# A change to a kernel

A Trainium2 kernel in raw Bass. Each change is traced through the code before it is run; then its result is given, and at the end why.

## The inputs

The reference program's inputs, by name, type and shape:

~~~text
x: float32 [16, 64, 256]
ctx_1024: float32 [16, 1601, 256]
L0_xattn_Wq: float32 [256, 256]
L0_xattn_bq: float32 [256]
L0_xattn_Wkv: float32 [256, 512]
L0_xattn_bkv: float32 [512]
L0_xattn_Wout: float32 [256, 256]
L0_xattn_bout: float32 [256]
L0_attn_w_qkv: float32 [256, 768]
L0_attn_w_out: float32 [256, 256]
L0_attn_b_out: float32 [256]
L0_ffn_gate_w: float32 [8, 256]
L0_ffn_w_gate: float32 [8, 256, 352]
L0_ffn_w_up: float32 [8, 256, 352]
L0_ffn_w_down: float32 [8, 352, 256]
L0_ffn_sw_gate: float32 [256, 704]
L0_ffn_sw_up: float32 [256, 704]
L0_ffn_sw_down: float32 [704, 256]
L1_xattn_W: float32 [256, 512]
L1_xattn_b: float32 [256]
L1_attn_mask: bool [4, 512]
L1_attn_W_qk: float32 [256, 1024]
L1_attn_W_v: float32 [256, 256]
L1_attn_W_out: float32 [256, 256]
L1_attn_b_out: float32 [256]
L1_attn_conv: float32 [8, 21]
L1_ffn_W1: float32 [8, 1024, 256]
L1_ffn_b1: float32 [8, 1024]
L1_ffn_W2: float32 [8, 256, 1024]
L1_ffn_b2: float32 [8, 256]
~~~

## The kernel

This version passes the check below. Parts that the changes do not touch are left out, as marked.

~~~python
import concourse.bass as bass
from concourse import mybir
from contextlib import ExitStack
f32 = mybir.dt.float32
f32r = mybir.dt.float32r
ALU = mybir.AluOpType
ACT = mybir.ActivationFunctionType
AX = mybir.AxisListType
P = 128
D = 256
CH = D // P
B, S = 16, 64
T = B * S // P
NK = 1601
NKP = NK + 1
# ... lines 16 to 20 left out
def ge(eng, sem, value):
    if isinstance(value, int) and value <= 0:
        return
    eng.wait_ge(sem, value)
RING = ("K", "V", "Q", "E", "W")
SCORES = ("mx", "st")
def xattn_phase(b, h, fill, chain, late):
    out, fill, late = [], list(fill), dict(late)
    for u in range(8):
        out.append(("mx", b, h, u))
        if fill and (u in (1, 3, 4, 6) or u >= 1 and len(fill) > 4):
            out.append(fill.pop(0))
    out += fill + chain[:2] + [("mt", b, h, 0)] + chain[2:3]
    for g in range(7):
        out.append(("st", b, h, g))
        if g == 0:
            out += chain[3:]
        if g >= 1:
            out.append(("pv", b, h, g - 1))
        out += late.get(g, [])
    return out + [("pv", b, h, 6)]
def xattn_order():
# ... lines 43 to 54 stand in the diff
CVCOLS = [(0, 800), (800, NKP)]
MXCOLS, MXN = [0, 400, 800, NK - 402], 402
DMAS_K, DMAS_Q = 12, 6
KROWS = 96 + 2 * 4
PIECE = NKP // 9
INIT_RAW, INIT_VALUES, INIT_ROWS, INIT_QUERIES, INIT_KEY_WEIGHTS = 1, 5, 7, 9, 10
TERMS = (0, 1, 0), (0, 0, 1)
def xattn_buffers(nc, ctx):
    sb = lambda n, s, d=f32: ctx.enter_context(nc.sbuf_tensor("xa_" + n, s, d))
    E = {
        "raw": sb("raw", [P, CH, NKP]),
        "KS": sb("keys", [KROWS, 8, NKP], f32r),
        "V": [sb(f"values{j}", [P, KT, VROW]) for j in range(2)],
        "wv": sb("wv", [P, CH, D]), "wk": sb("wk", [P, CH, D]),
# ... lines 69 to 75 stand in the diff
    sp.dma_start(X[:], w["x"].rearrange("(t p) n -> p t n", p=P)).then_inc(E["x_in"], 16)
    sp.dma_start(E["wk"][:], w["wk"]).then_inc(E["wk_in"], 16)
    for (lo, hi), landed in zip(CVCOLS, (E["raw_half"], E["raw_in"])):
        sp.dma_start(E["raw"][:, :, lo:min(hi, NK)], ctxT[0][:, :, lo:min(hi, NK)]).then_inc(landed, 16)
    sp.dma_start(consts[:], w["consts"]).then_inc(E["consts_in"], 16)
    sp.dma_start(E["wv"][:], w["wv"]).then_inc(E["wv_in"], 16)
    for n in ("wq", "bq", "bk", "bv", "wo"):
        sp.dma_start(E[n][:], w[n]).then_inc(E["w_in"], 16)
    sp.dma_start(E["bo"][:], w["bo"].rearrange("(a n) -> a n", a=1).to_broadcast([P, D])).then_inc(E["w_in"], 16)
def xattn_fill(nc, E):
    nc.gpsimd.memset(E["raw"][:, :, NK:NKP], 0.0).then_inc(E["init"], 1)
    for j in range(2):
        heads = E["V"][j][:, :, 0:H0 * VW].rearrange("p k (h s) -> p k h s", s=VW)
        nc.gpsimd.memset(heads[:, :, :, D0], 1.0).then_inc(E["init"], 1)
        nc.gpsimd.memset(E["V"][j][:, :, H0 * VW:VROW], 1.0).then_inc(E["init"], 1)
def xattn(nc, X, stats, lnT, consts, c, E, ln, w, csum):
    ctx = ExitStack()
    with ctx:
        sb = lambda n, s, d=f32: ctx.enter_context(nc.sbuf_tensor(n, s, d))
        sem = lambda n: ctx.enter_context(nc.semaphore(n))
        raw, KS, V, wo, bo = E["raw"], E["KS"], E["V"], E["wo"], E["bo"]
        wq, bq, bk, bvq = E["wq"], E["bq"], E["bk"], E["bv"]
        x_in, wk_in, wv_in, w_in, raw_in, init, rows_in = [E[n] for n in ("x_in", "wk_in", "wv_in", "w_in", "raw_in", "init", "rows_in")]
# ... lines 99 to 105 stand in the diff
        qtmp, qstage = sb("xa_qtmp", [P, 2, P]), sb("xa_qst", [P, 2, 2, P], f32r)
        PTN = 3
        PT = [sb(f"xa_pt{j}", [P, 2, 512]) for j in range(PTN)]
        o_sb = sb("xa_o", [P, 4, S])
        rec = sb("xa_rec", [P, 4, S])
        oN = sb("xa_on", [P, 4, P])
        mx = sb("xa_mx", [P, 4, 4])
# ... lines 113 to 116 left out
        wv = [sb(f"xa_wv{j}", [P, CH, D], f32r) for j in range(2)]
        SC = [ctx.enter_context(nc.psum_tensor(f"xa_sc{j}", [P, 2, 512], f32)) for j in range(2)]
        OP = [ctx.enter_context(nc.psum_tensor(f"xa_op{j}", [P, 512], f32)) for j in range(2)]
# ... lines 120 to 126 stand in the diff
        khi, klo = sem("xa_khi"), sem("xa_klo")
        kst_in = [sem(f"xa_kst_in{h}") for h in range(2)]
        q_in = [sem(f"xa_q_in{j}") for j in range(2)]
        sc_full = {k: sem(f"xa_{k}_full") for k in SCORES}
        mx_done, nm_done, mt_full, mrow = sem("xa_mx_done"), sem("xa_nm_done"), sem("xa_mt_full"), sem("xa_mrow")
        ex_done, pv_done, o_ev = sem("xa_ex_done"), sem("xa_pv_done"), sem("xa_o_ev")
        rec_done, on_done = sem("xa_rec_done"), sem("xa_on_done")
        stats_done = sem("xa_stats")
        qch = sem("xa_qch")
        order = xattn_order()
        ordinal, users = {}, {}
        for step in order:
# ... lines 139 to 147 left out
        def bank_before(step):
            users_ = users[RING if step[0] in RING else SCORES]
            n = users_.index(step)
# ... lines 151 to 156 stand in the diff
            def queries(t, j):
                for r in range(3):
                    for e in range(2):
                        sp.dma_start(QS[j][32 * r + 16 * e:32 * r + 16 * e + 16, :, e * S:(e + 1) * S].bitcast(f32),
# ... lines 161 to 170 stand in the diff
                        src.unsqueeze(1).to_broadcast([rows.stop - rows.start, 9 * (hi - lo), PIECE]))
# ... lines 172 to 187 stand in the diff
                    sp.wait_ge(sc_full["st"], nth(*step))
                    keys(b + 1, h)
                if k == "Q":
                    sp.wait_ge(init, INIT_QUERIES)
                    sp.wait_ge(free["Q"], nth(*step))
                    if b:
                        sp.wait_ge(sc_full["st"], nth("st", 2 * b - 2, 1, 6))
                    queries(b, 0)
                if (k, h, u) == ("mx", 0, 7) and b % 2 == 0:
                    if b:
                        sp.wait_ge(sc_full["st"], nth("st", b - 1, 1, 6))
                    queries(b // 2, 1)
        @block.gpsimd
        def _(pool):
            xattn_fill(nc, E)
            nc.gpsimd.memset(rec[0:8], 0.0).then_inc(init, 1)
            nc.gpsimd.memset(o_sb[0:8], 1.0).then_inc(init, 1)
            for j in range(2):
                nc.gpsimd.memset(QS[j][0:96].bitcast(f32), 0.0).then_inc(init, 1)
            pool.wait_ge(w_hi, 1)
            nc.gpsimd.tensor_tensor(wk[1][:], E["wk"][:], wk[0][:].bitcast(f32), ALU.subtract).then_inc(init, 1)
            for step in order:
# ... lines 210 to 216 stand in the diff
                    pool.wait_ge(hi_done, nth(*step) * 2)
                    lo, hi = CVCOLS[u]
                    nc.gpsimd.tensor_tensor(ctx_lo[:, :, lo:hi], raw[:, :, lo:hi],
                                            ctx_hi[:, :, lo:hi].bitcast(f32), ALU.subtract).then_inc(lo_done, 1)
                if k == "K":
                    lo, hi = KCOLS[u]
                    pool.wait_ge(khi, nth(*step))
                    nc.gpsimd.tensor_tensor(kstage[h][1][:, lo:hi], kraw[u % 2][:, 0:hi - lo],
                                            kstage[h][0][:, lo:hi].bitcast(f32), ALU.subtract).then_inc(klo, 1)
                if k == "E":
# ... lines 227 to 229 left out
                    nc.gpsimd.tensor_tensor(o_sb[:], o_sb[:], rec[:], ALU.mult).then_inc(on_done, 1)
                    pool.wait_ge(on_done, 2 * nth(*step) - 1)
                    nc.gpsimd.tensor_tensor(oN[:, :, (b % 2) * S:(b % 2 + 1) * S], o_sb[:],
                                            bvq[:].unsqueeze(2).to_broadcast([P, 4, S]), ALU.add).then_inc(on_done, 1)
        @block.scalar
        def _(act):
            act.wait_ge(wk_in, 16)
            nc.scalar.activation(wk[0][:], E["wk"][:], ACT.Copy).then_inc(w_hi, 1)
            act.wait_ge(var_done, 1)
            nc.scalar.activation(std[:], var[:], ACT.Sqrt).then_inc(std_done, 1)
            act.wait_ge(init, INIT_RAW)
            for (lo, hi), landed in zip(CVCOLS, (E["raw_half"], raw_in)):
                act.wait_ge(landed, 16)
                for ch in range(CH):
# ... lines 244 to 261 stand in the diff
                                         ACT.Identity, bias=bk[:, h:h + 1]).then_inc(free["K"], 1)
                    act.wait_ge(free["K"], nth(*step))
                    nc.scalar.activation(kstage[h][0][:, lo:hi], kr[:, 0:hi - lo], ACT.Copy).then_inc(khi, 1)
                elif k == "V":
# ... lines 266 to 270 left out
                    if u == 0 and b == 0:
                        act.wait_ge(init, INIT_VALUES)
                    vdst = V[b % 2][0:rows, 2 * u:2 * u + nt, 0:H0 * VW].rearrange("p k (h s) -> p k h s", s=VW)[:, :, :, 0:D0]
                    vsrc = PJ[bank(step)][0:rows, 0:nt * D].rearrange("p (k h s) -> p k h s", k=nt, s=D0)
                    for kk in range(nt):
                        ins = nc.scalar.activation(vdst[:, kk], vsrc[:, kk], ACT.Copy)
                    ins.then_inc(free["V"], 1)
                elif k == "st":
# ... lines 279 to 282 left out
                    nc.scalar.activation(PT[ptslot(step)][0:rows, 0:nt], SC[bank(step)][0:rows, 0:nt],
                                         ACT.Exp, scale=float(D0) ** -0.5).then_inc(ex_done, 1)
        @block.vector
        def _(dve):
            dve.wait_ge(x_in, 16)
            for t in range(T):
                nc.vector.bn_stats(stats[:, t], X[:, t]).then_inc(stat, 1)
            for t in range(T):
                dve.wait_ge(stat, t + 1)
                nc.vector.bn_aggr(mv[:, t], stats[:, t]).then_inc(stat, 1)
            dve.wait_ge(stat, 2 * T)
            nc.vector.tensor_scalar(var[:], mv[:, :, 1], 1e-5, None, ALU.add).then_inc(var_done, 1)
# ... lines 295 to 310 stand in the diff
                    if b == 0:
                        dve.wait_ge(init, INIT_RAW)
                    else:
                        dve.wait_ge(full["K"], nth("K", b - 1, 1, 2 * u + 1))
                        if u == 1:
                            dve.wait_ge(full["V"], nth("V", b - 1, 0, 6))
                        for ch in range(CH):
                            nc.vector.tensor_copy(ctx_hi[:, ch, lo:hi], raw[:, ch, lo:hi]).then_inc(hi_done, 1)
                    for ch in range(CH):
                        nc.vector.tensor_reduce(csum[:, ch, u, b:b + 1], raw[:, ch, lo:hi], AX.X, ALU.add).then_inc(csum_done, 1)
                elif k == "mx":
                    dve.wait_ge(sc_full["mx"], nth(*step))
                    if u == 0:
                        ge(dve, nm_done, nth("mt", b, h, 0) * 3 - 3)
                    nc.vector.tensor_reduce(mx[:, u // 2, 2 * (u % 2):2 * (u % 2) + 2],
                                            SC[bank(step)][:, :, 0:MXN], AX.X, ALU.max).then_inc(mx_done, 1)
                    if u == 7:
                        n0 = nth("mt", b, h, 0)
                        dve.wait_ge(mx_done, nth(*step))
                        nc.vector.tensor_reduce(nmx[:], mx[:], AX.X, ALU.max, negate=True).then_inc(nm_done, 1)
                        ge(dve, mt_full, n0 - 1)
                        dve.wait_ge(nm_done, n0 * 3 - 2)
                        nc.vector.tensor_copy(nm[:, :, 0], nmx[:]).then_inc(nm_done, 1)
                        dve.wait_ge(nm_done, n0 * 3 - 1)
                        nc.vector.tensor_tensor(nm[:, :, 1], nmx[:], nm[:, :, 0].bitcast(f32), ALU.subtract).then_inc(nm_done, 1)
                elif k == "mt":
                    dve.wait_ge(mt_full, nth(*step))
                    nc.vector.tensor_copy(QS[b % 2][96:KROWS, h::2, :],
# ... lines 339 to 344 stand in the diff
                    dve.wait_ge(qch, q0 * 2 - 1)
                    for j in range(2):
                        ge(dve, q_in[j], 16 * DMAS_Q * (q0 - 1))
                    nc.vector.tensor_copy(qstage[:, 0], qtmp[:]).then_inc(qch, 1)
                    dve.wait_ge(qch, q0 * 2)
                    nc.vector.tensor_tensor(qstage[:, 1], qtmp[:], qstage[:, 0].bitcast(f32), ALU.subtract).then_inc(free["Q"], 1)
                elif k == "E":
# ... lines 352 to 354 left out
                elif k == "W":
                    dve.wait_ge(full["W"], nth(*step))
                    dve.wait_ge(bo_added, T)
# ... lines 358 to 362 left out
                elif k == "pv" and u == 6:
                    dve.wait_ge(pv_done, nth(*step))
                    ge(dve, on_done, 2 * b)
                    nc.vector.tensor_copy(o_sb[:, 2 * h:2 * h + 2], OP[h][:, 0:2 * S].rearrange("p (a n) -> p a n", a=2)).then_inc(o_ev, 1)
        @block.tensor
# ... lines 368 to 380 stand in the diff
                    todo += [(l[0], r[0]), (l[0], r[1]), (l[1], r[0])]
                for n_, (l, r) in enumerate(todo):
                    last = mm(out, l, r, start=n_ == 0, stop=n_ == len(todo) - 1)
                return last
            def wait_bank(step):
# ... lines 386 to 389 left out
                pe.wait_ge({"mx": mx_done, "st": ex_done, "E": rec_done}.get(kind) or free[kind], nth(*before))
            for step in order:
                k, b, h, u = step
                if k in RING or k in SCORES:
# ... lines 394 to 401 stand in the diff
                    hs = slice(h * P, (h + 1) * P)
                    split_product(dst[:, 0:hi - lo], [(wk[0][:, ch, hs], wk[1][:, ch, hs]) for ch in range(CH)],
                                  [(ctx_hi[:, ch, lo:hi], ctx_lo[:, ch, lo:hi]) for ch in range(CH)]).then_inc(full["K"], 1)
                elif k == "V":
                    if (b, u) == (0, 0):
                        pe.wait_ge(wv_lo, 1)
                    for kk in range(2 if u < 6 else 1):
                        kt = 2 * u + kk
                        rows = P if kt < KT - 1 else KLAST
                        cs = slice(kt * P, kt * P + rows)
                        last = split_product(dst[0:rows, kk * D:(kk + 1) * D], [(ctx_hi[:, ch, cs], ctx_lo[:, ch, cs]) for ch in range(CH)],
                                             [(wv[0][:, ch, :], wv[1][:, ch, :]) for ch in range(CH)])
                    last.then_inc(full["V"], 1)
# ... lines 415 to 422 stand in the diff
                                      start=ch == 0, stop=ch == CH - 1)
                    last.then_inc(full["Q"], 1)
                elif k == "E":
                    pe.wait_ge(o_ev, nth(*step) * 2)
                    mm(dst[:, 0:4 * S], c["spread"][:], o_sb[:].rearrange("p a n -> p (a n)"), start=True, stop=True).then_inc(full["E"], 1)
                elif k == "W":
                    if u == 0:
                        pe.wait_ge(on_done, 2 * nth("E", 2 * b + 1, 0, 0))
                    for q in range(4):
# ... lines 432 to 439 stand in the diff
                    for kk in range(2):
                        lo = MXCOLS[2 * (u % 2) + kk]
                        last = mm(SC[bank(step)][:, kk, 0:MXN], QS[b % 2][0:96, pr, :], KS[0:96, pr, lo:lo + MXN], start=True, stop=True)
                    last.then_inc(sc_full["mx"], 1)
                elif k == "mt":
                    pe.wait_ge(nm_done, nth(*step) * 3)
                    ge(pe, o_ev, nth(*step) - 2)
                    mm(OP[h][96:KROWS, 0:P], nm[:].rearrange("p a r -> p (a r)").bitcast(f32), c["ident"][:],
                       start=True, stop=True, tile_position=(0, 96)).then_inc(mt_full, 1)
                elif k == "st":
                    if u == 0:
                        pe.wait_ge(rows_in, 16 * 5)
# ... lines 452 to 459 left out
                elif k == "pv":
# ... lines 461 to 472 left out
def stage_weights(nc, ctx, tag, sources, **shapes):
    W = {n: ctx.enter_context(nc.sbuf_tensor(f"{tag}_w_{n}", s, f32)) for n, s in shapes.items()}
    w_in = ctx.enter_context(nc.semaphore(f"{tag}_w_in"))
    return W, w_in, [(W[n][:], sources[n], w_in) for n in shapes]
LN_SEMS = ("stat", "var", "std", "norm", "tr", "ev_dve", "ev_act")
def layer_norm(nc, k, sems, X, stats, lnT, c, loads=(), also={}, y=None):
    ctx = ExitStack()
    with ctx:
        sb = lambda n, s, d=f32: ctx.enter_context(nc.sbuf_tensor(f"ln{k}_{n}", s, d))
        stat, var_done, std_done, norm, tr, ev_dve, ev_act = [sems[n] for n in LN_SEMS]
        s0, n0, t0 = k * (T + 1) + (T if k else 0), k * T, 4 * k
        a0 = s0 + (0 if k else T)
        mv = sb("mv", [P, T, 2])
        var, std, rstd = sb("var", [P, T]), sb("std", [P, T]), sb("rstd", [P, T])
        y = sb("y", [P, T, D]) if y is None else y
        PS = [ctx.enter_context(nc.psum_tensor(f"ln{k}_ps{j}", [P, 512], f32)) for j in range(4)]
        block = ctx.enter_context(nc.Block())
        @block.sync
        def _(sp):
# ... lines 492 to 494 left out
        def _(dve):
            if k == 0:
                for t in range(T):
                    nc.vector.bn_stats(stats[:, t], X[:, t]).then_inc(stat, 1)
            for t in range(T):
                if k == 0:
                    dve.wait_ge(stat, s0 + t + 1)
                nc.vector.bn_aggr(mv[:, t], stats[:, t]).then_inc(stat, 1)
            dve.wait_ge(stat, a0 + T)
            nc.vector.tensor_scalar(var[:], mv[:, :, 1], 1e-5, None, ALU.add).then_inc(var_done, 1)
            dve.wait_ge(std_done, k + 1)
            nc.vector.reciprocal(rstd[:], std[:]).then_inc(stat, 1)
            dve.wait_ge(stat, a0 + T + 1)
            for t in range(T):
                nc.vector.tensor_scalar(y[:, t], X[:, t], mv[:, t, 0:1], rstd[:, t:t + 1], ALU.subtract, ALU.mult).then_inc(norm, 1)
            for g in (1, 3):
                dve.wait_ge(tr, t0 + g + 1)
                nc.vector.tensor_copy(lnT[:, g % 2, (g // 2) * 512:(g // 2) * 512 + 512], PS[g][:]).then_inc(ev_dve, 1)
        @block.scalar
        def _(act):
            act.wait_ge(var_done, k + 1)
            nc.scalar.activation(std[:], var[:], ACT.Sqrt).then_inc(std_done, 1)
            if "act" in also:
                also["act"](act)
            for g in (0, 2):
                act.wait_ge(tr, t0 + g + 1)
                nc.scalar.activation(lnT[:, g % 2, (g // 2) * 512:(g // 2) * 512 + 512], PS[g][:], ACT.Copy).then_inc(ev_act, 1)
        @block.tensor
        def _(pe):
            for g in range(4):
                for a in range(4):
                    t = 4 * (g // 2) + a
                    pe.wait_ge(norm, n0 + t + 1)
                    last = nc.tensor.transpose(PS[g][:, a * P:(a + 1) * P], y[:, t, (g % 2) * P:(g % 2 + 1) * P], c["ident"])
                last.then_inc(tr, 1)
        @block.gpsimd
        def _(pool):
            if "pool" in also:
                also["pool"](pool)
def bias_row(nc, ctx, tag, source, w_in):
    row = ctx.enter_context(nc.sbuf_tensor(f"{tag}_brow", [P, D], f32))
    return row, [(row[:], source.rearrange("(a n) -> a n", a=1).to_broadcast([P, D]), w_in)]
def add_bias(nc, pool, X, row, w_in, loaded, added):
    pool.wait_ge(w_in, loaded)
    for t in range(T):
        nc.gpsimd.tensor_tensor(X[:, t], X[:, t], row[:], ALU.add).then_inc(added, 1)
ATTENTION_SEMS = ("ln_hi", "ln_lo", "w_hi", "w_lo", "pj", "pj_free", "v_free", "rot", "ones0", "ones1", "bias_added", "km_pool", "km_act", "v_in",
                  "s_full", "t_full", "o_full", "ot_full", "y_full", "mx", "sub", "exp", "t_ev", "rcp", "norm", "ot_ev", "y_ev", "stats")
def self_attention(nc, tag, sems, X, stats, lnT, c, W, w_in, bias, heads, dk, dv, mask, rope=False, conv_bias=None, loads=()):
# ... lines 544 to 548 left out
    with ctx:
        sb = lambda n, s, d=f32: ctx.enter_context(nc.sbuf_tensor(f"{tag}_{n}", s, d))
        sem = lambda n: ctx.enter_context(nc.semaphore(f"{tag}_{n}"))
# ... lines 552 to 554 left out
        WH, WL = [{n: sb(f"{x}_{n}", [P, CH, heads * dk], f32r) for n in names} for x in ("wh", "wl")]
# ... lines 556 to 562 left out
        mxt, rs = sb("mx", [P, heads]), sb("rs", [P, heads])
        oN, oT = sb("oN", [P, heads, dv]), sb("oT", [P, 2, P])
        bank = lambda n, k=1: ctx.enter_context(nc.psum_tensor(f"{tag}_{n}", [P, k, 512], f32))
# ... lines 566 to 570 left out
        ln_hi, ln_lo, w_hi, w_lo = [sems[n] for n in ("ln_hi", "ln_lo", "w_hi", "w_lo")]
# ... lines 572 to 575 left out
        mx_done, sub_done, exp_done = [sems[n] for n in ("mx", "sub", "exp")]
        t_ev, rcp_done, norm_done, ot_ev, y_ev = [sems[n] for n in ("t_ev", "rcp", "norm", "ot_ev", "y_ev")]
        if conv_bias is not None:
# ... lines 579 to 581 left out
            ext_done, ext_out, cb_in, bias_done = [sem(n) for n in ("ext_done", "ext_out", "cb_in", "bias")]
# ... lines 583 to 591 left out
        def over_tiles(eng, step, before, after):
# ... lines 593 to 596 left out
        def projected(eng, half):
            eng.wait_ge(pj_free, T // 2 + half * (nproj // 2))
            if rope:
                eng.wait_ge(rot_done, half * (nproj // 4))
# ... lines 601 to 603 left out
        def zeros_and_ones(eng, e):
            rows_ = slice(e * S, (e + 1) * S)
            eng.memset(Vd[rows_, :, :, 1 - e, :], 0.0).then_inc(ones[e], 1)
            eng.memset(Vd[rows_, :, :, e, dv], 1.0).then_inc(ones[e], 1)
        @block.sync
        def _(sp):
            if conv_bias is not None:
                sp.dma_start(ext[:, E0:E0 + NPOS], conv).then_inc(cb_in, 16)
                sp.wait_ge(ext_done, 2)
                L = 2 * S - 1
                sp.dma_start(scratch.rearrange("h (r l) -> h r l", l=L), ext[:].unsqueeze(1).to_broadcast([heads, S, L])).then_inc(ext_out, 16)
# ... lines 615 to 621 left out
        def _(pe):
            mm = nc.tensor.matmul
            pe.wait_ge(w_in, loaded)
# ... lines 625 to 634 left out
            for m, (name, ch, g) in enumerate(order):
# ... lines 636 to 638 left out
                cs, ts = slice(ch * P, (ch + 1) * P), slice(g * 512, (g + 1) * 512)
# ... lines 640 to 663 left out
                    last = nc.tensor.transpose(TP[:, pr, :], Pr[:, 2 * pr:2 * pr + 2].rearrange("p e s -> p (e s)"), c["ident"])
# ... lines 665 to 679 left out
                    last = nc.tensor.transpose(OV[:, 1, k * P:(k + 1) * P], oN[:].rearrange("p h d -> p (h d)")[:, k * P:(k + 1) * P], c["ident"])
# ... lines 681 to 704 left out
        def _(pool):
# ... lines 706 to 727 left out
        def _(dve):
# ... lines 729 to 744 left out
            turns = 0
# ... lines 746 to 799 left out
        def _(act):
# ... lines 801 to 850 left out
NE = 8
# ... lines 852 to 858 left out
def expert_buffers(nc, ctx, w):
    sb = lambda n, s: ctx.enter_context(nc.sbuf_tensor(f"moe_{n}", s, f32))
# ... lines 861 to 864 left out
    w_in = ctx.enter_context(nc.semaphore("moe_w_in"))
    XG, YG = [nc.dram_tensor(f"moe_{n}", (NT * P, D), f32, kind="Internal").ap() for n in ("slots_in", "slots_out")]
# ... lines 867 to 872 left out
def shared_splits(nc, ctx, buffers, rows_done):
    _, _, _, gu_raw, dn_raw, w_in, loaded, _, _, _ = buffers
    gu = [[ctx.enter_context(nc.sbuf_tensor(f"moe_gu{j}{k}", [P, CH, 2, FE], f32r)) for k in range(2)] for j in range(2)]
    dn = [[ctx.enter_context(nc.sbuf_tensor(f"moe_dn{j}{k}", [P, 3, D], f32r)) for k in range(2)] for j in range(2)]
    hi, lo = [ctx.enter_context(nc.semaphore(f"moe_w_{n}")) for n in ("hi", "lo")]
    parts = ((gu[0], gu_raw[0]), (dn[0], dn_raw[0]), (gu[1], gu_raw[1]), (dn[1], dn_raw[1]))
    def high(act):
        act.wait_ge(w_in, loaded)
        for part, raw in parts:
            nc.scalar.activation(part[0][:], raw, ACT.Copy).then_inc(hi, 1)
    def low(pool, n):
        part, raw = parts[n]
        pool.wait_ge(hi, n + 1)
        nc.gpsimd.tensor_tensor(part[1][:], raw, part[0][:].bitcast(f32), ALU.subtract).then_inc(lo, 1)
    def first(pool):
        pool.wait_ge(*rows_done)
        low(pool, 0)
    return gu, dn, lo, low, {"act": high, "pool": first}
# ... lines 891 to 901 left out
def experts(nc, tag, X, y, stats, lnT, c, buffers, splits):
    ctx = ExitStack()
    with ctx:
        sb = lambda n, s, d=f32: ctx.enter_context(nc.sbuf_tensor(f"{tag}_{n}", s, d))
        sem = lambda n: ctx.enter_context(nc.semaphore(f"{tag}_{n}"))
        ex, gate, mc, _, _, w_in, loaded, XG, YG, last_experts = buffers
        gu, dn, w_lo, low_part, _ = splits
# ... lines 909 to 914 left out
        steps, tiles, first, last8 = sb("steps", [P, NE, NE]), sb("tiles", [P, NE]), sb("first", [P, NE]), sb("last8", [P, NE])
# ... lines 916 to 959 left out
        def _(sp):
# ... lines 961 to 974 left out
        def _(pe):
# ... lines 976 to 1032 left out
                        last = nc.tensor.transpose(XP[:, q, :], XS[i % NXS][:, q * P:(q + 1) * P], c["ident"])
# ... lines 1034 to 1050 left out
                        last = nc.tensor.transpose(HP[:, f, :], h32[i % 2][:, f * P:(f + 1) * P], c["ident"])
# ... lines 1052 to 1060 left out
        def _(act):
# ... lines 1062 to 1097 left out
        def _(pool):
# ... lines 1099 to 1119 left out
        def _(dve):
# ... lines 1121 to 1185 left out
            def multiplied(step):
# ... lines 1187 to 1199 left out
                V.tensor_tensor(h32[(j - 1) % 2][rows, cols], sg[(j - 1) % 2][rows, cols], GU[(j - 1) % 2][rows, 1, cols], ALU.mult).then_inc(mul_done, 1)
            def lower_part(n):
# ... lines 1202 to 1205 left out
                V.tensor_tensor(h[1][0:hi - lo, f, s_], h32[(nth("su", 1, n) - 1) % 2][0:hi - lo], h[0][0:hi - lo, f, s_].bitcast(f32),
                                ALU.subtract).then_inc(hlo_done[1], 1)
            for k in range(CH):
                dve.wait_ge(ln_hi, k + 1)
                V.tensor_tensor(lnL[:, k], lnT[:, k], lnH[:, k].bitcast(f32), ALU.subtract).then_inc(ln_lo, 1)
# ... lines 1211 to 1254 left out
def context_means(nc, csum, mean, wide, mean_done, wide_done):
    def add_parts(pool):
        nc.gpsimd.tensor_tensor(mean[:], csum[:, :, 0], csum[:, :, 1], ALU.add).then_inc(mean_done, 1)
    def widen(act):
        act.wait_ge(mean_done, 1)
        for k in range(CH):
            nc.scalar.activation(wide[:, k], mean[:, k].unsqueeze(2).to_broadcast([P, B, S]), ACT.Copy, scale=1.0 / NK).then_inc(wide_done, 1)
    return {"pool": add_parts, "act": widen}
def mean_context(nc, tag, X, stats, lnT, W, w_in, bias, wide, wide_done):
    ctx = ExitStack()
    with ctx:
        sem = lambda n: ctx.enter_context(nc.semaphore(f"{tag}_{n}"))
        PS = [ctx.enter_context(nc.psum_tensor(f"{tag}_ps{j}", [P, 512], f32)) for j in range(2)]
        full, read, bias_added, stats_done = [sem(n) for n in ("full", "read", "bias_added", "stats")]
        block = ctx.enter_context(nc.Block())
        @block.gpsimd
        def _(pool):
            add_bias(nc, pool, X, bias, w_in, 16 * 3, bias_added)
        @block.tensor
        def _(pe):
            pe.wait_ge(w_in, 16 * 3)
# ... lines 1276 to 1285 left out
        def _(dve):
# ... lines 1287 to 1297 left out
def grouped_ffn(nc, tag, X, lnT, c, w, W, w_in, out):
    ctx = ExitStack()
    with ctx:
        sb = lambda n, s, d=f32: ctx.enter_context(nc.sbuf_tensor(f"{tag}_{n}", s, d))
        sem = lambda n: ctx.enter_context(nc.semaphore(f"{tag}_{n}"))
# ... lines 1303 to 1308 left out
        b_in = sem("b_in")
        h_full, h_ev, y_full, y_ev = sem("h_full"), sem("h_ev"), sem("y_full"), sem("y_ev")
        r_done, out_done = sem("r_done"), [sem(f"out_done{j}") for j in range(2)]
        block = ctx.enter_context(nc.Block())
        @block.sync
        def _(sp):
            sp.dma_start(b1[:], w["b1"]).then_inc(b_in, 16)
            for t in range(NG, T):
                sp.wait_ge(y_full, t - NG + 1)
                sp.wait_ge(r_done, t - NG + 1)
                for dst, src in group_loads(w, W[t % NG], t):
                    sp.dma_start(dst, src).then_inc(w_in[t % NG], 16)
        @block.tensor
        def _(pe):
            mm = nc.tensor.matmul
            for t in range(T):
                j, wj = t % 2, t % NG
                pe.wait_ge(w_in[wj], (t // NG + 1) * 48)
                for g in range(2):
                    ge(pe, h_ev, t * 2 + (g - 3))
                    for f in range(4):
                        for k in range(CH):
                            last = mm(HP[2 * j + g][:, f, :], w1[wj][:, k, (4 * g + f) * P:(4 * g + f + 1) * P], lnT[:, k, t * P:(t + 1) * P],
# ... lines 1332 to 1340 left out
        def _(dve):
# ... lines 1342 to 1355 left out
        def _(act):
# ... lines 1357 to 1361 left out
CONST = {"ident": P, "spread": P, "cos": S, "sin": S, "lower": NE * NE, "quarter": 4}
H1, DQK1, DV1 = 8, 64, 32
def program(nc, a, out):
    ctx = ExitStack()
    with ctx:
        sb = lambda n, s, d=f32: ctx.enter_context(nc.sbuf_tensor(n, s, d))
        X = sb("X", [P, T, D])
        stats = sb("stats", [P, T, 6])
        lnT = sb("lnT", [P, CH, T * P])
        consts = sb("consts", [P, sum(CONST.values())])
        csum = sb("csum", [P, CH, 2, B])
        ln = {n: ctx.enter_context(nc.semaphore(f"ln_{n}")) for n in LN_SEMS}
# ... lines 1374 to 1379 left out
        E = xattn_buffers(nc, xa_parts)
        names = {k: a["xa_" + k] for k in ("wq", "bq", "wk", "bk", "wv", "bv", "wo", "bo")}
        xattn(nc, X, stats, lnT, consts, c, E, ln, names | {k: a[k] for k in ("x", "consts", "ctxT")}, csum)
        xa_parts.close()
        later = ctx.enter_context(ExitStack())
        moe_stack = ExitStack()
        moe = {k: a["moe_" + k] for k in ("gate", "sgu", "sdown", "ex", "consts", "zero")}
        expert_parts, expert_loads = expert_buffers(nc, moe_stack, moe)
        with ExitStack() as parts:
            wide = [P, CH, H0 * D0]
            W, w_in, loads = stage_weights(nc, parts, "sa", {k: a["sa_" + k] for k in ("q", "qr", "k", "kr", "v", "o")},
                                           q=wide, qr=wide, k=wide, kr=wide, v=[P, CH, 2, P], o=[P, 2, D])
            row, row_load = bias_row(nc, parts, "sa", a["sa_bo"], w_in)
            layer_norm(nc, 1, ln, X, stats, lnT, c, loads=loads + row_load)
            self_attention(nc, "sa", att, X, stats, lnT, c, W, w_in, row, H0, D0, D0, c["quarter"], rope=True, loads=expert_loads)
        y = moe_stack.enter_context(nc.sbuf_tensor("moe_y", [P, T, D], f32))
        splits = shared_splits(nc, moe_stack, expert_parts, (ln["norm"], 3 * T))
        layer_norm(nc, 2, ln, X, stats, lnT, c, also=splits[4], y=y)
        experts(nc, "moe", X, y, stats, lnT, c, expert_parts, splits)
        moe_stack.close()
        wide = [P, CH, H1 * DQK1]
        W_sb, w_in_sb, loads_sb = stage_weights(nc, later, "sb", {k: a["sb_" + k] for k in ("q", "k", "v", "o")},
# ... lines 1402 to 1410 left out
        with ExitStack() as parts:
# ... lines 1412 to 1414 left out
            layer_norm(nc, 3, ln, X, stats, lnT, c, loads=loads_mc + row_load_mc + loads_sb + row_load_sb,
                       also=context_means(nc, csum, mean, spread, mean_done, wide_done))
            mean_context(nc, "mc", X, stats, lnT, W_mc, w_in_mc, row_mc, spread, wide_done)
# ... lines 1418 to 1420 left out
        layer_norm(nc, 4, ln, X, stats, lnT, c, also={"pool": attention_sems_cleared})
        scratch = nc.dram_tensor("bias_scratch", (H1, S * (2 * S - 1)), f32, kind="Internal").ap()
        self_attention(nc, "sb", att, X, stats, lnT, c, W_sb, w_in_sb, row_sb, H1, DQK1, DV1, None,
                       conv_bias=(a["sb_conv"], scratch), loads=gf_loads)
        layer_norm(nc, 5, ln, X, stats, lnT, c)
        grouped_ffn(nc, "gf", X, lnT, c, gf_dram, gf_W, gf_in, out)
def shape_constants():
# ... lines 1428 to 1436 left out
    parts = {
        "ident": np.eye(P),
# ... lines 1439 to 1451 left out
def kernel(**inputs):
# ... lines 1453 to 1468 left out
    w_q, w_k, w_v = np.split(i["L0_attn_w_qkv"], 3, axis=1)
# ... lines 1470 to 1479 left out
    W = i["L1_xattn_W"]
# ... lines 1481 to 1517 left out
~~~

## The check

Each version is built for the chip and then run in the instruction-level simulator with its race detector on. The run must end, and the outputs must be finite and agree with the reference within bounds. A version can fail by a data race, a semaphore race, a deadlock, NaN or inf, wrong values, a read of memory that it has not written, or a refusal by the build. The simulator fills memory that was never written with NaN and refuses most reads of bytes that still belong to an earlier tile.

## Change 1, to the kernel above

~~~diff
--- before.py
+++ after.py
@@ -43,12 +43,14 @@
     K = lambda b, h: [("K", b, h, u) for u in range(4)] if b < B else []
     V = lambda b, lo, hi: [("V", b, 0, u) for u in range(lo, hi)] if b < B else []
     split = lambda b: [("cv", b, 0, u) for u in range(2)] if b < B else []
-    o = split(0) + K(0, 0)[:2] + [("Q", 0, 0, 0)] + K(0, 0)[2:] + V(0, 0, 4) + K(0, 1) + V(0, 4, 7) + split(1)
+    turns = [("L", 0, 0, u) for u in range(2)]
+    o = turns[:1] + split(0) + K(0, 0)[:2] + [("Q", 0, 0, 0)] + K(0, 0)[2:] + turns[1:] + V(0, 0, 7) + split(1)
     for b in range(B):
         queries = {2: [("Q", b // 2 + 1, 0, 0)]} if b % 2 and b + 1 < B else {}
         e = [("E", b - 1, 0, 0)] if b else []
         w = [("W", b // 2 - 1, 0, u) for u in range(2)] if b and b % 2 == 0 else []
-        o += xattn_phase(b, 0, K(b + 1, 0), V(b + 1, 0, 4), {1: e} | queries)
+        first = K(0, 1) if b == 0 else []
+        o += xattn_phase(b, 0, first + K(b + 1, 0), V(b + 1, 0, 4), {1: e} | queries)
         o += xattn_phase(b, 1, K(b + 1, 1) + w, V(b + 1, 4, 7), {1: split(b + 2)[:1], 4: split(b + 2)[1:]})
     return o + [("E", B - 1, 0, 0)] + [("W", T - 1, 0, u) for u in range(2)]
 KCOLS = [(0, 400), (400, 800), (800, 1200), (1200, NKP)]
@@ -69,7 +71,7 @@
         "wq": sb("wq", [P, CH, D]), "bq": sb("bq", [P, 2]), "bk": sb("bk", [P, CH]),
         "bv": sb("bv", [P, 4]), "wo": sb("wo", [P, 4, D]), "bo": sb("bo", [P, D]),
     }
-    for n in ("x_in", "consts_in", "wv_in", "wk_in", "raw_in", "raw_half", "w_in", "init", "rows_in"):
+    for n in ("keys_in", "x_in", "consts_in", "wv_in", "wk_in", "raw_in", "raw_half", "w_in", "init", "rows_in"):
         E[n] = ctx.enter_context(nc.semaphore("xa_" + n))
     return E
 def xattn_loads(sp, E, w, X, consts, ctxT):
@@ -99,7 +101,7 @@
         ctxT = w["ctxT"]
         stat, var_done, std_done, norm, tr, ev_dve, ev_act = [ln[n] for n in LN_SEMS]
         mv = sb("xa_mv", [P, T, 2])
-        var, std, rstd = sb("xa_var", [P, T]), sb("xa_std", [P, T]), sb("xa_rstd", [P, T])
+        var, std, rstd, shift = [sb("xa_" + n, [P, T]) for n in ("var", "std", "rstd", "shift")]
         ctx_hi, ctx_lo = sb("xa_ctx_hi", [P, CH, NKP], f32r), sb("xa_ctx_lo", [P, CH, NKP], f32r)
         kstage = [[sb(f"xa_kst_{n}{h}", [P, NKP], f32r) for n in ("hi", "lo")] for h in range(2)]
         QS = [sb(f"xa_queries{j}", [KROWS, 8, P], f32r) for j in range(2)]
@@ -120,7 +122,7 @@
         PJ = [ctx.enter_context(nc.psum_tensor(f"xa_pj{j}", [P, 512], f32)) for j in range(2)]
         LNP = [SC[g // 2][:, g % 2, :] for g in range(4)]
         y = [PT[t // 4][:].rearrange("p k n -> p (k n)")[:, t % 4 * D:(t % 4 + 1) * D] for t in range(T)]
-        w_hi, wv_lo, bo_added = [sem("xa_" + n) for n in ("w_hi", "wv_lo", "bo_added")]
+        w_hi, wv_lo, bo_added, norm_act = [sem("xa_" + n) for n in ("w_hi", "wv_lo", "bo_added", "norm_act")]
         hi_done, lo_done, csum_done = sem("xa_hi_done"), sem("xa_lo_done"), sem("xa_csum_done")
         full = {k: sem(f"xa_{k}_full") for k in RING}
         free = {k: sem(f"xa_{k}_free") for k in RING if k != "E"}
@@ -151,6 +153,10 @@
             return users_[n - 2] if n >= 2 else None
         def ptslot(step):
             return (nth(*step) - 1) % PTN
+        def keys_landed(eng, b, h):
+            if (b, h) == (0, 0):
+                eng.wait_ge(E["keys_in"], 16 * DMAS_K // 2)
+            eng.wait_ge(kst_in[h], 16 * (DMAS_K * (b + 1) - (0 if h else DMAS_K // 2)))
         block = ctx.enter_context(nc.Block())
         @block.sync
         def _(sp):
@@ -161,10 +167,10 @@
                                      qstage[64 * e:64 * e + 64, TERMS[1][r], :, j * S:(j + 1) * S].bitcast(f32)).then_inc(q_in[j], 16)
             def keys(b, h):
                 sp.wait_ge(klo, nth("K", b, h, 3))
-                for r in range(3):
-                    for q in range(4):
+                for q in range(4):
+                    for r in range(3):
                         sp.dma_start(KS[32 * r:32 * r + 32, 2 * q + h, :].bitcast(f32),
-                                     kstage[h][TERMS[0][r]][32 * q:32 * q + 32].bitcast(f32)).then_inc(kst_in[h], 16)
+                                     kstage[h][TERMS[0][r]][32 * q:32 * q + 32].bitcast(f32)).then_inc(E["keys_in"] if (b, h) == (0, 0) and q < 2 else kst_in[h], 16)
             def constant_rows(tile, rows, lo, hi):
                 src = tile[0:rows.stop - rows.start].rearrange("p a n -> p (a n)")[:, 0:PIECE]
                 return (KS[rows, lo:hi].rearrange("p s (m n) -> p (s m) n", n=PIECE).bitcast(f32),
@@ -172,16 +178,15 @@
             xattn_loads(sp, E, w, X, consts, ctxT)
             sp.wait_ge(init, INIT_ROWS)
             sp.dma_start(*constant_rows(rec, slice(96, KROWS), 0, 8)).then_inc(rows_in, 16)
+            sp.wait_ge(rows_in, 16)
+            for a in range(4):
+                sp.dma_start(*constant_rows(o_sb, slice(96 + 2 * a, 98 + 2 * a), 2 * a, 2 * a + 2)).then_inc(rows_in, 16)
             for step in order:
                 k, b, h, u = step
                 if (k, u) == ("cv", 1) and b + 1 < B:
                     sp.wait_ge(csum_done, nth(*step) * 2)
                     sp.wait_ge(lo_done, nth(*step))
                     sp.dma_start(raw[:, :, 0:NK], ctxT[b + 1]).then_inc(raw_in, 16)
-                    if b == 0:
-                        sp.wait_ge(rows_in, 16)
-                        for a in range(4):
-                            sp.dma_start(*constant_rows(o_sb, slice(96 + 2 * a, 98 + 2 * a), 2 * a, 2 * a + 2)).then_inc(rows_in, 16)
                 if step in (("K", 0, 0, 3), ("K", 0, 1, 3)):
                     keys(0, h)
                 if (k, u) == ("st", 6) and b + 1 < B:
@@ -210,7 +215,8 @@
                 k, b, h, u = step
                 if step == ("mx", 0, 0, 0):
                     pool.wait_ge(w_in, 16 * 6)
-                    pool.wait_ge(norm, T)
+                    pool.wait_ge(norm, T // 2)
+                    pool.wait_ge(norm_act, T // 2)
                     for t in range(T):
                         nc.gpsimd.tensor_tensor(X[:, t], X[:, t], bo[:], ALU.add).then_inc(bo_added, 1)
                 if k == "cv":
@@ -244,18 +250,22 @@
                     nc.scalar.activation(ctx_hi[:, ch, lo:hi], raw[:, ch, lo:hi], ACT.Copy).then_inc(hi_done, 1)
             act.wait_ge(wv_in, 16)
             nc.scalar.activation(wv[0][:], E["wv"][:], ACT.Copy).then_inc(w_hi, 1)
-            for g in (0, 2):
-                act.wait_ge(tr, g + 1)
-                nc.scalar.activation(lnT[:, 0, (g // 2) * 512:(g // 2) * 512 + 512], LNP[g], ACT.Copy).then_inc(ev_act, 1)
-            act.wait_ge(w_in, 16 * 6)
-            act.wait_ge(wv_lo, 1)
+            act.wait_ge(stat, 2 * T + 2)
+            for t in range(T // 2, T):
+                nc.scalar.activation(y[t], X[:, t], ACT.Identity, bias=shift[:, t:t + 1], scale=rstd[:, t:t + 1]).then_inc(norm_act, 1)
             for step in order:
                 k, b, h, u = step
+                if k == "L":
+                    act.wait_ge(tr, 2 * u + 1)
+                    nc.scalar.activation(lnT[:, 0, u * 512:u * 512 + 512], LNP[2 * u], ACT.Copy).then_inc(ev_act, 1)
+                if step == ("K", 0, 0, 0):
+                    act.wait_ge(w_in, 16 * 6)
+                    act.wait_ge(wv_lo, 1)
                 if k == "K":
                     lo, hi = KCOLS[u]
                     act.wait_ge(full["K"], nth(*step))
                     if u == 0 and b:
-                        act.wait_ge(kst_in[h], 16 * DMAS_K * b)
+                        keys_landed(act, b - 1, h)
                     kr = kraw[u % 2]
                     ge(act, klo, nth(*step) - 2)
                     nc.scalar.activation(kr[:, 0:hi - lo], PJ[bank(step)][:, 0:hi - lo],
@@ -295,16 +305,16 @@
             dve.wait_ge(std_done, 1)
             nc.vector.reciprocal(rstd[:], std[:]).then_inc(stat, 1)
             dve.wait_ge(stat, 2 * T + 1)
-            for t in range(T):
+            nc.vector.scalar_tensor_tensor(shift[:], mv[:, :, 0], -1.0, rstd[:], ALU.mult, ALU.mult).then_inc(stat, 1)
+            for t in range(T // 2):
                 nc.vector.tensor_scalar(y[t], X[:, t], mv[:, t, 0:1], rstd[:, t:t + 1], ALU.subtract, ALU.mult).then_inc(norm, 1)
             dve.wait_ge(w_hi, 2)
             nc.vector.tensor_tensor(wv[1][:], E["wv"][:], wv[0][:].bitcast(f32), ALU.subtract).then_inc(wv_lo, 1)
-            for g in (1, 3):
-                dve.wait_ge(tr, g + 1)
-                nc.vector.tensor_copy(lnT[:, 1, (g // 2) * 512:(g // 2) * 512 + 512], LNP[g]).then_inc(ev_dve, 1)
-            dve.wait_ge(w_in, 16 * 6)
             for step in order:
                 k, b, h, u = step
+                if k == "L":
+                    dve.wait_ge(tr, 2 * u + 2)
+                    nc.vector.tensor_copy(lnT[:, 1, u * 512:u * 512 + 512], LNP[2 * u + 1]).then_inc(ev_dve, 1)
                 if k == "cv":
                     lo, hi = CVCOLS[u]
                     dve.wait_ge(raw_in if b or u else E["raw_half"], 16 * (b + 1))
@@ -339,6 +349,8 @@
                                           OP[h][96:KROWS, 0:P].unsqueeze(1).to_broadcast([KROWS - 96, 4, P])).then_inc(mrow, 1)
                 elif k == "Q":
                     q0 = nth(*step)
+                    if b == 0:
+                        dve.wait_ge(w_in, 16 * 6)
                     dve.wait_ge(full["Q"], q0)
                     nc.vector.tensor_tensor(qtmp[:], PJ[bank(step)][:, 0:2 * P].rearrange("p (h n) -> p h n", h=2),
                                             bq[:].unsqueeze(2).to_broadcast([P, 2, P]), ALU.add).then_inc(qch, 1)
@@ -368,13 +380,13 @@
         def _(pe):
             mm = nc.tensor.matmul
             pe.wait_ge(E["consts_in"], 16)
-            for g in range(4):
-                for a in range(4):
-                    t = 4 * (g // 2) + a
-                    pe.wait_ge(norm, t + 1)
-                    last = nc.tensor.transpose(LNP[g][:, a * P:(a + 1) * P], y[t][:, g % 2 * P:(g % 2 + 1) * P], c["ident"])
-                last.then_inc(tr, 1)
-            pe.wait_ge(init, INIT_KEY_WEIGHTS)
+            def turns(half):
+                for g in (2 * half, 2 * half + 1):
+                    for a in range(4):
+                        t = 4 * half + a
+                        pe.wait_ge(norm_act if half else norm, a + 1)
+                        last = nc.tensor.transpose(LNP[g][:, a * P:(a + 1) * P], y[t][:, g % 2 * P:(g % 2 + 1) * P], c["ident"])
+                    last.then_inc(tr, 1)
             def split_product(out, lh, rh):
                 todo = []
                 for l, r in zip(lh, rh):
@@ -394,8 +406,12 @@
                     wait_bank(step)
                 if k in RING:
                     dst = PJ[bank(step)]
-                if k == "K":
+                if k == "L":
+                    turns(u)
+                elif k == "K":
                     lo, hi = KCOLS[u]
+                    if step == ("K", 0, 0, 0):
+                        pe.wait_ge(init, INIT_KEY_WEIGHTS)
                     if u in (0, 2) and h == 0:
                         pe.wait_ge(hi_done, nth("cv", b, 0, u // 2) * 2)
                         pe.wait_ge(lo_done, nth("cv", b, 0, u // 2))
@@ -415,8 +431,8 @@
                 elif k == "Q":
                     if b == 0:
                         pe.wait_ge(w_in, 16 * 6)
-                        pe.wait_ge(ev_act, 2)
-                        pe.wait_ge(ev_dve, 2)
+                        pe.wait_ge(ev_act, 1)
+                        pe.wait_ge(ev_dve, 1)
                     for half in range(2):
                         for ch in range(CH):
                             last = mm(dst[:, half * P:(half + 1) * P], wq[:, ch, half * P:(half + 1) * P], lnT[:, ch, b * P:(b + 1) * P],
@@ -432,8 +448,13 @@
                         last = mm(dst[:, 0:P], oN[:, q], wo[:, q, u * P:(u + 1) * P], start=q == 0, stop=q == 3)
                     last.then_inc(full["W"], 1)
                 elif k == "mx":
+                    if step == ("mx", 0, 0, 0):
+                        pe.wait_ge(ev_act, 2)
+                        pe.wait_ge(ev_dve, 2)
+                        pe.wait_ge(E["keys_in"], 16 * DMAS_K // 2)
+                    if u == (4 if step[:3] == ("mx", 0, 0) else 0):
+                        keys_landed(pe, b, h)
                     if u == 0:
-                        pe.wait_ge(kst_in[h], 16 * DMAS_K * (b + 1))
                         if h == 0:
                             pe.wait_ge(q_in[b % 2], 16 * DMAS_Q * (b // 2 + 1))
                     pr = 2 * (u // 2) + h
~~~

### Trace

1. Hunks in diff order.
- Order: new "L" steps; `K(0, 1)` leaves the opening and becomes fill of phase (0,0); `V(0, 0, 7) + split(1)` ends the opening.
- Semaphores `keys_in` and `norm_act`, buffer `shift` [128, 8], helper `keys_landed`.
- `keys`: q becomes the outer loop; the first six DMAs of (0,0) count on `keys_in`.
- The `o_sb` constant rows of KS move ahead of the SP loop.
- Pool waits on `norm` and `norm_act`, 4 each.
- ACT normalises tiles 4..7; the lnT evacuations move into L steps; the w_in and wv_lo waits move to K(0,0,0).
- DVE: `shift` adds one increment of `stat`; `norm` is raised only 4 times; the w_in wait moves to Q.
- PE: `turns(half)`; the init wait moves to K; the Q waits become 1; the mx waits change.

2. `shift`. DVE raises `stat` 8 + 8 times, the reciprocal makes 17, and `dve.wait_ge(stat, 2 * T + 1)` is 17, so `rstd` is complete before `scalar_tensor_tensor` reads it. The result is (mean × -1) × rstd, all in SBUF. ACT waits for 18 and then computes rstd·x + shift into `y[4..7]`. The Trainium skill says an ACTIVATE takes scale and bias as per-partition pointer operands, so the form is legal.

3. L steps. `turns(0)` writes SC[0] (g = 0, 1) and `turns(1)` writes SC[1] (g = 2, 3). `tr` goes 1, 2, 3, 4. ACT waits 1 then 3 and DVE 2 then 4, matching `2 * u + 1` and `2 * u + 2`. Can L1 starve? ACT issues all four `norm_act` increments before its loop. Q(0) reads lnT columns 0..127, written by L0, and it waits ev_act 1 and ev_dve 1. The first mx writes SC[0] only after both reach 2. These close.

4. Start of the loops. DVE makes `wv_lo` after w_hi 2, which ACT raises before the loop. PE's K(0,0,0) needs init 10: pool gives 1 + 4 + 1 + 1 + 2 + 1 = 10. The o_sb rows need init 7, the seventh increment being the `o_sb` memset, and `sp.wait_ge(rows_in, 16)` orders the zero rows before the ones.

5. `keys_in`. q < 2 with three r gives 6 × 16 = 96, and `16 * DMAS_K // 2` is 96. kst_in[0] then gets 96 for b = 0, and `keys_landed` asks 16 × (12 − 6) = 96; for b = 1 it asks 288 = 96 + 192. For h = 1 the first value is 192. mx(0,0,0..3) reads slots 0 and 2, which are q = 0 and 1. These agree.

6. Order around K(0,1). The opening is L0, cv(0,0), cv(0,1), K(0,0,0..1), Q, K(0,0,2..3), L1, V(0..6), cv(1,0), cv(1,1). Phase (0,0) then has fill of eight: K(0,1,0..3), K(1,0,0..3). By hand: u = 0 gives mx0 with no fill; u = 1 gives mx1, K(0,1,0); u = 2 gives mx2, then K(0,1,1) because seven are left; u = 3 gives mx3, K(0,1,2); u = 4 gives mx4, K(0,1,3).

7. Does cv(1) overwrite `ctx_hi` while K(0,1) still needs batch 0? DVE guards it with `dve.wait_ge(full["K"], nth("K", b - 1, 1, 2 * u + 1))`. For cv(1,0) that is K(0,1,1), the sixth K step, so the value is 6. No overwrite happens, but this wait now points forward in the order.

8. Can K(0,1,1) be reached while DVE stands at cv(1,0)? PE has no cv work, so it finishes V, then mx0 into one SC tile and mx1 into the other, then K(0,1,0), bringing full["K"] to 5. K's PJ banks are released by ACT and need no DVE step here: the Q entry before them is already done. Next is mx2. There are two SC tiles, and `return users_[n - 2] if n >= 2 else None` gives mx0 as the earlier user. `pe.wait_ge({"mx": mx_done, ...` therefore asks mx_done 1.

9. Who raises mx_done? Only DVE, in `elif k == "mx"`, by `tensor_reduce(...).then_inc(mx_done, 1)`. In DVE's walk of the same `order`, mx0 comes after cv(1,0) and cv(1,1). DVE is held at cv(1,0) for full["K"] 6; PE is held at mx2 for mx_done 1; K(0,1,1), which would give the 6, lies behind mx2 on PE's in-order stream. Neither ACT nor pool raises either semaphore. The cycle is closed. Previously K(0,1) stood before `split(1)`, so the wait pointed backwards. Lines defining `nth` and the first part of `wait_bank` are left out, but the printed return and wait carry the argument.

10. Does any engine avoid it by timing? Each stream is fixed and both waits are counts, so every schedule stops there. SP may have loaded raw for batch 1 after cv(0,1); that changes nothing.

11. Later places. `norm` now ends xattn at 4, while layer_norm 1 keeps n0 = 8 and waits 9..16; DVE reaches only 12, so PE would hang at t = 4. `stat` ends at 18 while a0 is 17, so `wait_ge(stat, a0 + T)` = 25 is met after seven of eight bn_aggr, and the tensor_scalar could read mv of tile 7 early. The skill warns that the Vector engine's drain does not make such a read safe. Both lie behind xattn and are not reached.

12. Weighing. The DVE–PE cycle in batch 0 is certain and earliest; the stat race and norm hang come later. Nothing printed before it shows a race. The forecast is a deadlock, with DVE at cv(1,0) and PE at mx(0,0,2).

Verdict before the run: it deadlocks (chance of passing: 2 in 100).

### Result

The version deadlocked.

~~~text
DeadlockException: Deadlock detected!
simulate(): machine quiescent with 43 timeline(s) still parked — deadlock:
  core 0 I-1174: parked on SemWait { wait: SyncWait { sync_type: semaphore, id: 152, ant_name: Some("xa_K_full"), wait_mode: sem_ge_imm, wait_value: Some(6), wait_reg: None }, receive_overhead_ns: 4 }
  core 0 I-2862: parked on SemWait { wait: SyncWait { sync_type: semaphore, id: 152, ant_name: Some("xa_K_full"), wait_mode: sem_ge_imm, wait_value: Some(6), wait_reg: None }, receive_overhead_ns: 7 }
  core 0 I-4322: parked on SemWait { wait: SyncWait { sync_type: semaphore, id: 169, ant_name: Some("xa_mx_done"), wait_mode: sem_ge_imm, wait_value: Some(1), wait_reg: None }, receive_overhead_ns: 29 }
[cut]
~~~

## Trying a fix

Step 9 found it: the two waits for `xa_K_full` 6 fit DVE at cv(1,0), whose increment comes from K(0,1,1), and `xa_mx_done` 1 fits PE at mx(0,0,2). The printed message is cut. `split(1)` must follow `K(0, 1)`; step 11's `norm` and `stat` counts need mending too.

~~~diff
--- before.py
+++ after.py
@@ -45,10 +45,10 @@
     split = lambda b: [("cv", b, 0, u) for u in range(2)] if b < B else []
     turns = [("L", 0, 0, u) for u in range(2)]
-    o = turns[:1] + split(0) + K(0, 0)[:2] + [("Q", 0, 0, 0)] + K(0, 0)[2:] + turns[1:] + V(0, 0, 7) + split(1)
+    o = turns[:1] + split(0) + K(0, 0)[:2] + [("Q", 0, 0, 0)] + K(0, 0)[2:] + turns[1:] + V(0, 0, 7)
     for b in range(B):
         queries = {2: [("Q", b // 2 + 1, 0, 0)]} if b % 2 and b + 1 < B else {}
         e = [("E", b - 1, 0, 0)] if b else []
         w = [("W", b // 2 - 1, 0, u) for u in range(2)] if b and b % 2 == 0 else []
-        first = K(0, 1) if b == 0 else []
+        first = K(0, 1) + split(1) if b == 0 else []
         o += xattn_phase(b, 0, first + K(b + 1, 0), V(b + 1, 0, 4), {1: e} | queries)
         o += xattn_phase(b, 1, K(b + 1, 1) + w, V(b + 1, 4, 7), {1: split(b + 2)[:1], 4: split(b + 2)[1:]})
@@ -502,5 +502,5 @@
         sb = lambda n, s, d=f32: ctx.enter_context(nc.sbuf_tensor(f"ln{k}_{n}", s, d))
         stat, var_done, std_done, norm, tr, ev_dve, ev_act = [sems[n] for n in LN_SEMS]
-        s0, n0, t0 = k * (T + 1) + (T if k else 0), k * T, 4 * k
+        s0, n0, t0 = k * (T + 1) + (T + 1 if k else 0), k * T - (T // 2 if k else 0), 4 * k
         a0 = s0 + (0 if k else T)
         mv = sb("mv", [P, T, 2])
@@ -1415,5 +1415,5 @@
             self_attention(nc, "sa", att, X, stats, lnT, c, W, w_in, row, H0, D0, D0, c["quarter"], rope=True, loads=expert_loads)
         y = moe_stack.enter_context(nc.sbuf_tensor("moe_y", [P, T, D], f32))
-        splits = shared_splits(nc, moe_stack, expert_parts, (ln["norm"], 3 * T))
+        splits = shared_splits(nc, moe_stack, expert_parts, (ln["norm"], 3 * T - T // 2))
         layer_norm(nc, 2, ln, X, stats, lnT, c, also=splits[4], y=y)
         experts(nc, "moe", X, y, stats, lnT, c, expert_parts, splits)
~~~

The fill becomes K(0,1), cv(1,0), cv(1,1), K(1,0), so each of these waits points backwards. The later bases follow from `stat` 18 and `norm` 4: layer 1 waits for 26 and 5 to 12, and `rows_done` becomes 20. The ten-entry fill leaves K(1,0) after mx7, still before V(1). The main risk is a left-out line that uses the old counts, or a race that the deadlock hid. Chance of passing: 82 in 100.

The patched version passed the check.

The run confirms the patched version in the simulator; it was not run on a chip. The patch cures the deadlock and keeps K(0,1) in phase (0,0). In that phase K(1,0,0), which change 1 placed after mx6, now follows mx7 with the rest of K(1,0); later phases keep their interleaving. No run tested the count hunks alone.

The first try says "the two waits for `xa_K_full` 6 fit DVE at cv(1,0)"; DVE can hold only one of them. The other fits ACT at K(0,1,1), where `act.wait_ge(full["K"], nth(*step))` also asks for 6.

## Why change 1 failed

Counted waits in fixed streams that need each other never end. That rule comes from the code: DVE's wait in the cv steps names a K step, so that K step must not depend on DVE work placed later. In the passing kernel the same wait stood, protected by an order that put `K(0, 1)` before `split(1)`.

A second rule holds for `stat` and `norm`: a semaphore carried into a later block must be waited on from the count at which the earlier block really leaves it.

A chip would hang too: the waits are in the program, and the Trainium skill's page on debugging hangs lists unsatisfiable semaphore waits as a cause.

The trace in hindsight. The forecast before the run was right. Steps 7 to 9 decided it, and they hold. Step 9 leaned on unprinted lines of `nth` and `wait_bank`; the reported values settle that doubt.

Step 11's second fault recounts: xattn leaves `norm` at 4, so DVE reaches 12 while t = 4 needs 13; `stat` starts at 18, so 25 comes after seven `bn_aggr`. It lay behind the deadlock and was never run by itself. The patched version lacks it, since its bases start from 4 and 18.

To carry over. When steps are moved in one order list that several engines walk, recheck each wait that names another step: if the named step now comes later, look for a step, up to and including the named one, at which its producer needs, directly or through other engines, work that the waiting engine does only after that wait.
